# A change to a kernel

A Trainium2 kernel in raw Bass. Each change is traced through the code before it is run; then its result is given, and at the end why.

## The inputs

The reference program's inputs, by name, type and shape:

~~~text
L0_attn_x: float32 [32, 256, 128]
L0_attn_W_in: float32 [128, 512]
L0_attn_b_in: float32 [512]
L0_attn_conv_w: float32 [256, 1, 4]
L0_attn_conv_b: float32 [256]
L0_attn_W_xp: float32 [256, 32]
L0_attn_b_xp: float32 [32]
L0_attn_W_dt: float32 [256, 256]
L0_attn_b_dt: float32 [256]
L0_attn_A_log: float32 [256, 16]
L0_attn_D_skip: float32 [256]
L0_attn_W_out: float32 [256, 128]
L0_attn_b_out: float32 [128]
L0_attn_alpha: float32 [128]
L0_attn_beta: float32 [128]
L0_ffn_Wg: float32 [128, 8]
L0_ffn_W1: float32 [8, 128, 176]
L0_ffn_W2: float32 [8, 128, 176]
L0_ffn_W3: float32 [8, 176, 128]
L0_ffn_Ws1: float32 [128, 352]
L0_ffn_Ws2: float32 [128, 352]
L0_ffn_Ws3: float32 [352, 128]
~~~

## The kernel

This version passes the check below. Parts that the changes do not touch are left out, as marked.

~~~python
import math
from contextlib import ExitStack
import numpy as np
import concourse.bass as bass
from concourse import mybir
def macaron_kernel(nc, x, W_in, b_in, conv_w, conv_b, W_xp, b_xp, W_dt, b_dt, A_log, D_skip, W_out, b_out,
                   alpha, beta, Wg, W1, W2, W3, Ws1, Ws2, Ws3, out):
    F32, BF16, U32 = mybir.dt.float32, mybir.dt.bfloat16, mybir.dt.uint32
    ALU, ACT = mybir.AluOpType, mybir.ActivationFunctionType
    BATCH, LEN, C = x.shape
    E, _, H = W1.shape
    HS = Ws1.shape[1]
    DI = W_in.shape[1] // 2
    NS = A_log.shape[1]
    TAPS = conv_w.shape[2]
    P = 128
    NSEQ = 2
    TG = NSEQ * LEN
    TILES = TG // P
    G = BATCH // NSEQ
    HALVES = DI // P
    EH = E * H
    NCHUNK = -(-(EH + HS) // P)
    ECHUNK = EH // P
    LAST = EH + HS - (NCHUNK - 1) * P
    SLOTS = 2 * NS
    DI_TG = HALVES * TG
    PAD = TAPS - 1
    LN_EPS, STD_EPS = 1e-5, 1e-6
    PARTS = 3
    KP = 32 * PARTS
    ORDER = list(range(ECHUNK, NCHUNK)) + list(range(ECHUNK))
    def rows(j):
        return LAST if j == NCHUNK - 1 else P
    PLAN = {
        1: ["gate_y"], 2: ["outproj"], 3: ["x1n", "outT"], 4: ["resid_ln"], 5: ["ln_scale"], 6: ["ln_out"],
        7: ["stats1"], 8: ["norm1"], 9: ["xT1"], 10: ["logits1"], 11: ["route1"], 12: ["weights1"], 13: ["wT1"],
        14: ["stats0"], 15: ["norm0"], 16: ["yT0"], 17: ["addy0", "xT0"], 18: ["stats2", "logits0"],
        19: ["norm2", "route0"], 20: ["xT2", "weights0"], 21: ["in0"], 22: ["in1"], 23: ["conv0", "in2"],
        24: ["conv1", "in3"], 25: ["dt0"], 26: ["dt1"], 27: ["xproj"], 28: ["bcparts", "wT0"],
        29: ["delta", "bcT"], 31: ["yT1", "addy1"],
    }
    UP0, UP1 = 0, 15
    MISC_ENTRY = ["xT0", "logits0", "wT0"]
    MISC_LEAD = ["yT0", "xT2", "in0", "in1", "in2", "in3", "dt0", "dt1", "xproj", "bcT"]
    MISC_TAIL = ["outproj", "outT", "xT1", "logits1", "wT1", "yT1"]
    def enters(k):
        return not isinstance(k, int) or 0 <= k + 2 < G
    def lead(k):
        return not isinstance(k, int) or 0 <= k + 1 < G
    def scans(k):
        return not isinstance(k, int) or 0 <= k < G
    def tail(k):
        return not isinstance(k, int) or k >= 1
    def misc_list(k):
        names = (enters(k) * MISC_ENTRY) + (lead(k) * MISC_LEAD) + (tail(k) * MISC_TAIL)
        return [n for s in range(SLOTS) for n in PLAN.get(s, []) if n in names]
    def before(k, names_of):
        if isinstance(k, int):
            return sum(len(names_of(i)) for i in range(-2, k))
        return sum(len(names_of(i)) for i in range(-2, 1)) + (k - 1) * len(names_of(1))
    def turn(k, name):
        return before(k, misc_list) + misc_list(k).index(name) + 1
    def turn_last(k, name):
        after = misc_list(k - 1 if isinstance(k, int) else 0)
        return before(k, misc_list) - (len(after) - 1 - after.index(name))
    def ffn_no(k, f):
        if isinstance(k, int) and k < 1:
            return k + 1
        if isinstance(k, int) and k >= G - 1:
            return 2 * (G - 1) + (k - (G - 1))
        return 2 * k + f
    def route_no(k, step):
        return ffn_no(k, 1) if step.endswith("1") else ffn_no(k + 1, 0)
    def fcount(k, f, per, n):
        return ffn_no(k, f) * per + n
    def f_parity(k, f):
        return ffn_no(k, f) % 2 if isinstance(k, int) else f
    def up_unit(k, slot):
        if UP0 <= slot < UP0 + NCHUNK and lead(k):
            return 0, slot - UP0
        if UP1 <= slot < UP1 + NCHUNK and tail(k):
            return 1, slot - UP1
        return None
    def gate_unit(k, slot):
        return up_unit(k, slot - 1) if slot else None
    def back_unit(k, slot):
        return up_unit(k, slot - 2) if slot > 1 else None
    def iterations(engine, body):
        body(-2, 0)
        body(-1, 1)
        body(0, 0)
        with engine.Fori(1, G - 3, 2) as k:
            body(k, 1)
            body(k + 1, 0)
        for k in range(G - 3, G + 1):
            body(k, k % 2)
    ctx = ExitStack()
    with ctx:
        def sb(name, shape, dt=F32):
            return ctx.enter_context(nc.sbuf_tensor(name, shape, dt))
        def pb(name, shape=(P, TG)):
            return ctx.enter_context(nc.psum_tensor(name, list(shape), F32))
        def sem(name):
            return ctx.enter_context(nc.semaphore(name))
        XS = 4
        xres = sb("xres", [P, XS, TILES, C])
# ... lines 108 to 115 left out
        conv_w_c = sb("conv_w_c", [P, HALVES, TAPS])
# ... lines 117 to 124 left out
        alpha_b = sb("alpha_b", [P, C])
        beta_b = sb("beta_b", [P, C])
# ... lines 127 to 136 left out
        mv = [sb(f"mv{f}", [P, TILES, 2]) for f in range(2)]
        mv1 = sb("mvx", [P, 2, TILES, 2])
        rstd1 = sb("rstdx", [P, 2, TILES])
        mvr = sb("mvr", [P, TILES, 2])
        varp = sb("varp", [P, 4, TILES])
        rstd = [sb(f"rstd{f}", [P, TILES]) for f in range(2)]
        stdr = sb("stdr", [P, 3, TILES])
# ... lines 144 to 160 left out
        NSILU = 4
# ... lines 162 to 165 left out
        xin = sb("xin", [P, HALVES, NSEQ, PAD + LEN])
        conv = sb("conv", [P, HALVES, NSEQ, LEN])
        xconv = [sb(f"xconv{i}", [P, HALVES, TG]) for i in range(2)]
        zs = [sb(f"zs{i}", [P, HALVES, TG]) for i in range(2)]
        dpre = sb("dpre", [P, HALVES, TG])
        dtmp = sb("dtmp", [P, HALVES, TG])
        delta = [sb(f"delta{i}", [P, HALVES, TG]) for i in range(2)]
        du = [sb(f"du{i}", [P, HALVES, TG]) for i in range(2)]
# ... lines 174 to 176 left out
        bcparts = sb("bcparts", [P, TILES, KP], BF16)
        bcT = [sb(f"bcT{i}", [KP, TG], BF16) for i in range(2)]
        NA, NC = 4, 4
# ... lines 180 to 185 left out
        yg = sb("yg", [P, HALVES, TG])
        oT = sb("oT", [P, TG])
        rtok = sb("rtok", [P, TILES, C])
# ... lines 189 to 209 left out
        xin_ready, conv_ready, xconv_ready = sem("xin_ready"), sem("conv_ready"), sem("xconv_ready")
        zs_ready, logterm_ready, softplus_chain = sem("zs_ready"), sem("logterm_ready"), sem("softplus_chain")
        delta_ready, du_ready, bcparts_ready = sem("delta_ready"), sem("du_ready"), sem("bcparts_ready")
        decay_ready, b_full, c_full, crow_ready = sem("decay_ready"), sem("b_full"), sem("c_full"), sem("crow_ready")
        dbx_done, scan_done, prod_done, acc_done = sem("dbx_done"), sem("scan_done"), sem("prod_done"), sem("acc_done")
        yg_ready = sem("yg_ready")
        x_added = sem("x_added")
        dve_stats, dve_route, dve_conv, dve_bc, dve_fin = (sem(n) for n in (
            "dve_stats", "dve_route", "dve_conv", "dve_bc", "dve_fin"))
        class Chain:
            def __init__(self, engine, sem, per, number):
                self.engine, self.sem, self.per, self.at, self.n = engine, sem, per, number * per, 0
            def link(self, ins):
                self.n += 1
                ins.then_inc(self.sem, 1)
                self.engine.wait_ge(self.sem, self.at + self.n)
            def end(self):
                assert self.n == self.per, (self.n, self.per)
        N_CONSTS, N_MADE = 22, 19
        ROUTE_LINKS, FIN_LINKS = 13, 7
        block = ctx.enter_context(nc.Block())
        @block.sync
        def _(sp):
            def load(g, slot):
                sp.dma_start(xres[:, slot, :, :],
                             x[bass.ds(g * NSEQ, NSEQ)].rearrange("b (t p) c -> p (b t) c", p=P)).then_inc(x_loaded, 16)
            def store(g, slot, k):
                sp.wait_ge(misc_taken, turn(k, "yT1"))
                sp.wait_ge(x_loaded, 16 * min(g + XS, G) if isinstance(k, int) else 16 * (g + XS))
                sp.dma_start(out[bass.ds(g * NSEQ, NSEQ)].rearrange("b (t p) c -> p (b t) c", p=P),
                             xres[:, slot, :, :]).then_inc(x_stored, 16)
                sp.wait_ge(x_stored, 16 * (g + 1))
            for g in range(XS):
                load(g, g)
                sp.wait_ge(x_loaded, 16 * (g + 1))
            with sp.Fori(1, G - XS + 1) as k:
                store(k - 1, (k - 1) % XS, k)
                load(k - 1 + XS, (k - 1) % XS)
            for k in range(G - XS + 1, G + 1):
                store(k - 1, (k - 1) % XS, k)
        @block.gpsimd
        def _(pool):
            made = 0
            def made_one(ins):
                nonlocal made
                made += 1
                ins.then_inc(consts_made, 1)
                pool.wait_ge(consts_made, made)
            made_one(nc.gpsimd.memset(ident[:], 0.0))
            made_one(nc.gpsimd.memset(ident_bf[:], 0.0))
# ... lines 260 to 276 left out
            for q in range(PARTS):
                part = sel_w[32 * q:32 * q + 32, :, :]
                made_one(nc.gpsimd.affine_select(out=part, in_=part, compare_op=ALU.is_ge, fill=0.0, base=H - 1,
                                                 pattern=[[-P, ECHUNK], [-1, P]], channel_multiplier=H))
            def power(dst, src, exponent, ready, done, value):
                pool.wait_ge(ready, value)
                nc.gpsimd.tensor_tensor(dst, src, exponent, ALU.pow).then_inc(done, 1)
            def body(k, odd):
                for slot in range(SLOTS):
                    for step in PLAN.get(slot, []):
                        if step == "stats0" and enters(k):
                            power(rstd[0][:], varp[:, 0, :], pow_mhalf[:], var_ready[0], rstd_ready[0], k + 3)
                        elif step == "stats1" and tail(k):
                            power(rstd[1][:], varp[:, 1, :], pow_mhalf[:], var_ready[1], rstd_ready[1], k)
                        elif step == "stats2" and lead(k):
                            power(rstd1[:, 1 - odd, :], varp[:, 2, :], pow_mhalf[:], var_ready[2],
                                  rstd_ready[2], k + 2)
                        elif step == "resid_ln" and tail(k):
                            power(stdr[:, 0, :], varp[:, 3, :], pow_half[:], var_ready[3], rstd_ready[3], k)
                        elif (step == "route0" and enters(k)) or (step == "route1" and tail(k)):
                            n = route_no(k, step) + 1
                            pool.wait_ge(drop_ready, n)
                            nc.gpsimd.tensor_tensor(edrop[:], euler[:], drop[:], ALU.pow).then_inc(edrop_ready, 1)
                    if scans(k) and slot % 2 == 0:
                        s = slot // 2
                        c_all = crow[:, s % NC, :].unsqueeze(1).to_broadcast([P, HALVES, TG])
                        pool.wait_ge(scan_done, NS * k + s + 1)
                        pool.wait_ge(crow_ready, NS * k + s + 1)
                        if s == 0:
                            nc.gpsimd.tensor_tensor(yacc[odd][:], hist[:, s % 2, :, :], c_all, ALU.mult
                                                    ).then_inc(prod_done, 1)
                        else:
                            if s > 2 or not isinstance(k, int) or k > 0:
                                pool.wait_ge(acc_done, (NS - 1) * k + s - 2 + (s == 1))
                            nc.gpsimd.tensor_tensor(prod[:, s % 2, :, :], hist[:, s % 2, :, :], c_all, ALU.mult
                                                    ).then_inc(prod_done, 1)
                        if s > 1:
                            accumulate(k, odd, s - 1)
                        if s == NS - 1:
                            accumulate(k, odd, s)
            def accumulate(k, odd, s):
                pool.wait_ge(prod_done, NS * k + s + 1)
                if s > 1:
                    pool.wait_ge(acc_done, (NS - 1) * k + s - 1)
                nc.gpsimd.tensor_tensor(yacc[odd][:], yacc[odd][:], prod[:, s % 2, :, :], ALU.add
                                        ).then_inc(acc_done, 1)
            iterations(pool, body)
        @block.scalar
        def _(act):
            n_const = 0
            def const(dst, src):
                nonlocal n_const
                n_const += 1
                act.dma_start(dst, src).then_inc(consts_loaded, 16)
            with nc.allow_non_contiguous_dma(reason="small constants in column form"):
                const(a_log[:], A_log.rearrange("(h p) s -> p h s", p=P))
# ... lines 333 to 358 left out
            def take(k, name):
                act.wait_ge(misc_full, turn(k, name))
            def decays(g, par, states):
                for s in states:
                    if s >= NA or not isinstance(g, int) or g > 0:
                        act.wait_ge(scan_done, NS * g + s - NA + 1)
                    if s == 0:
                        act.wait_ge(delta_ready, g + 1)
                    for half in range(HALVES):
                        d = delta[par][:, half, :].rearrange("p (b t) -> p b t", b=NSEQ)
                        ins = nc.scalar.activation(decay[:, s % NA, half, :, 1:LEN], d[:, :, 1:LEN], ACT.Exp,
                                                   scale=a_neg[:, half, s:s + 1])
                    ins.then_inc(decay_ready, 1)
            def copy_c(g, s):
                act.wait_ge(c_full, NS * g + s + 1)
                if s >= NC or not isinstance(g, int) or g > 0:
                    act.wait_ge(prod_done, NS * g + s - NC + 1)
                nc.scalar.activation(crow[:, s % NC, :], ps_bc[:], ACT.Copy).then_inc(crow_ready, 1)
            def body(k, odd):
                nxt = 1 - odd
                for slot in range(SLOTS):
# ... lines 380 to 394 left out
                    for step in PLAN.get(slot, []):
# ... lines 396 to 423 left out
                            nc.scalar.activation(zs[nxt][:, half, :], ps_m[:], ACT.Silu,
                                                 bias=b_in_c[:, HALVES + half:HALVES + half + 1]
                                                 ).then_inc(misc_taken, 1)
                        elif step in ("conv0", "conv1") and lead(k):
                            half = int(step[4])
                            act.wait_ge(conv_ready, HALVES * (k + 1) + half + 1)
                            nc.scalar.activation(xconv[nxt][:, half, :],
                                                 conv[:, half, :, :].rearrange("p b t -> p (b t)"), ACT.Silu,
                                                 bias=conv_b_c[:, half:half + 1]).then_inc(xconv_ready, 1)
                        elif step in ("dt0", "dt1") and lead(k):
                            half = int(step[2])
# ... lines 435 to 437 left out
                            if half == HALVES - 1:
                                act.wait_ge(misc_taken, turn(k, "dt1"))
                                chain = Chain(act, softplus_chain, 2, k + 1)
                                chain.link(nc.scalar.activation(dtmp[:], dpre[:], ACT.Abs))
# ... lines 442 to 450 left out
        def _(dve):
            nc.vector.memset(xin[:, :, :, 0:PAD], 0.0).then_inc(pads_zero, 1)
            nc.vector.memset(decay[:, :, :, :, 0:1], 0.0).then_inc(pads_zero, 1)
            nc.vector.memset(wparts[:], 0.0).then_inc(pads_zero, 1)
            nc.vector.memset(bcparts[:], 0.0).then_inc(pads_zero, 1)
            dve.wait_ge(a_exped, 1)
            nc.vector.tensor_scalar(a_neg[:], a_exp[:], -1.0, None, ALU.mult).then_inc(a_ready, 1)
            nc.vector.memset(mid[:], 0.0).then_inc(pads_zero, 1)
            dve.wait_ge(consts_loaded, 16 * N_CONSTS)
            dve.wait_ge(consts_made, N_MADE)
            dve.wait_ge(pads_zero, 5)
            def plain_wait():
                dve.wait_ge(pads_zero, 5)
            def statistics(src, which, agg, signal_n, number, scale, shift):
                chain = Chain(dve, dve_stats, 2, number)
                for t in range(TILES):
                    ins = nc.vector.bn_stats(bnst[:, which, t, :], src[:, t, :])
                chain.link(ins)
                nc.vector.memset(carrier[:], 0.0)
                for t in range(TILES):
                    ins = nc.vector.bn_aggr(agg[:, t, :], bnst[:, which, t, :])
                chain.link(ins)
                chain.end()
                nc.vector.tensor_scalar(varp[:, which, :], agg[:, :, 1], scale, shift, ALU.mult, ALU.add
                                        ).then_inc(var_ready[which], 1)
            STATS = {"stats0": 0, "stats1": 1, "stats2": 2, "resid_ln": 3}
            def stats_list(k):
                there = {"stats0": enters(k), "stats1": tail(k), "stats2": lead(k), "resid_ln": tail(k)}
                return [STATS[n] for s in range(SLOTS) for n in PLAN.get(s, []) if there.get(n)]
            def stats_no(k, which):
                return before(k, stats_list) + stats_list(k).index(which)
            def normalise(dst, src, agg, inv):
                for t in range(TILES):
                    ins = nc.vector.tensor_scalar(dst[:, t, :], src[:, t, :], agg[:, t, 0:1], inv[:, t:t + 1],
                                                  ALU.subtract, ALU.mult)
                return ins
            def split(chain, whole, rem, rem2, parts, width):
                hi, md, lo = (parts[:, :, 32 * q:32 * q + width] for q in range(PARTS))
                chain.link(nc.vector.tensor_copy(hi, whole))
                chain.link(nc.vector.tensor_tensor(rem, whole, hi, ALU.subtract))
                chain.link(nc.vector.tensor_copy(md, rem))
                chain.link(nc.vector.tensor_tensor(rem2, rem, md, ALU.subtract))
                return nc.vector.tensor_copy(lo, rem2)
            route_chain = fin_chain = None
            def input_term(g, par, s):
                dve.wait_ge(b_full, NS * g + s + 1)
                if s == 0:
                    dve.wait_ge(du_ready, g + 1)
                nc.vector.tensor_tensor(dbx[:, s % 2, :, :], du[par][:],
                                        ps_bc[:].unsqueeze(1).to_broadcast([P, HALVES, TG]), ALU.mult
                                        ).then_inc(dbx_done, 1)
            def body(k, odd):
                nonlocal route_chain, fin_chain
                nxt = 1 - odd
                entering, ahead, behind = (k + 2) % XS, (k + 1) % XS, (k - 1) % XS if tail(k) else 0
                for slot in range(SLOTS):
                    d = gate_unit(k, slot)
                    if d is not None:
# ... lines 509 to 515 left out
                        if j >= ECHUNK:
                            if not isinstance(n, int) or n >= NSILU:
                                dve.wait_ge(down_done, n - NSILU + 1)
                            nc.vector.tensor_tensor(gated[0:r, place, :], silu[0:r, place, :], ps_h2[pos % 2][0:r, :],
                                                    ALU.mult).then_inc(gate_done, 1)
                        else:
                            nc.vector.tensor_tensor(mid[:, pos % 2, :], silu[:, place, :], ps_h2[pos % 2][:], ALU.mult
# ... lines 523 to 528 left out
                    if scans(k) and slot % 2 == 0:
# ... lines 530 to 534 left out
                        nc.vector.tensor_tensor_scan(hist[:, s % 2, :, :].rearrange("p h t -> p (h t)"),
                                                     decay[:, s % NA, :, :, :].rearrange("p h b t -> p (h b t)"),
                                                     dbx[:, s % 2, :, :].rearrange("p h t -> p (h t)"), 0.0,
                                                     ALU.mult, ALU.add).then_inc(scan_done, 1)
                    if d is not None and j < ECHUNK:
                        dve.wait_ge(mid_done, fcount(k, f, ECHUNK, pos - (NCHUNK - ECHUNK) + 1))
# ... lines 541 to 545 left out
                    for step in PLAN.get(slot, []):
                        if step == "stats0" and enters(k):
                            plain_wait()
                            dve.wait_ge(x_loaded, 16 * (k + 3))
                            statistics(xres[:, entering, :, :], 0, mv[0], 0, stats_no(k, 0), 1.0, LN_EPS)
                        elif step == "stats1" and tail(k):
                            plain_wait()
                            dve.wait_ge(x_added, k)
                            statistics(xres[:, behind, :, :], 1, mv[1], 1, stats_no(k, 1), 1.0, LN_EPS)
                        elif step == "stats2" and lead(k):
                            plain_wait()
                            dve.wait_ge(misc_taken, turn(k, "yT0"))
                            statistics(xres[:, ahead, :, :], 2, mv1[:, nxt, :, :], 2, stats_no(k, 2), 1.0, LN_EPS)
                        elif step == "norm0" and enters(k):
                            dve.wait_ge(rstd_ready[0], k + 3)
                            normalise(xn[0], xres[:, entering, :, :], mv[0], rstd[0]).then_inc(norm_ready[0], 1)
                        elif step == "norm1" and tail(k):
                            dve.wait_ge(rstd_ready[1], k)
                            normalise(xn[1], xres[:, behind, :, :], mv[1], rstd[1]).then_inc(norm_ready[1], 1)
                        elif step == "norm2" and lead(k):
                            dve.wait_ge(rstd_ready[2], k + 2)
# ... lines 567 to 609 left out
                            xr = xres[:, behind if f else ahead, :, :].rearrange("p t c -> p (t c)")
                            nc.vector.scalar_tensor_tensor(xr, ps_m[:], 0.5, xr, ALU.mult, ALU.add
                                                           ).then_inc(misc_taken, 1)
                        elif step in ("conv0", "conv1") and lead(k):
                            half = int(step[4])
                            acc = conv[:, half, :, :]
                            dve.wait_ge(misc_taken, turn(k, f"in{half}"))
                            chain = Chain(dve, dve_conv, TAPS - 1, HALVES * (k + 1) + half)
                            ins = nc.vector.tensor_scalar(acc, xin[:, half, :, 0:LEN], conv_w_c[:, half, 0:1], None,
                                                          ALU.mult)
                            for tap in range(1, TAPS):
                                chain.link(ins)
                                ins = nc.vector.scalar_tensor_tensor(acc, xin[:, half, :, tap:tap + LEN],
                                                                     conv_w_c[:, half, tap:tap + 1], acc,
                                                                     ALU.mult, ALU.add)
                            chain.end()
                            ins.then_inc(conv_ready, 1)
                        elif step == "delta" and lead(k):
                            dve.wait_ge(logterm_ready, k + 2)
                            nc.vector.scalar_tensor_tensor(delta[nxt][:], dpre[:], 0.0, dtmp[:], ALU.max, ALU.add
                                                           ).then_inc(delta_ready, 1)
                            dve.wait_ge(delta_ready, k + 2)
                            nc.vector.tensor_tensor(du[nxt][:], delta[nxt][:], xconv[nxt][:], ALU.mult
                                                    ).then_inc(du_ready, 1)
                        elif step == "bcparts" and lead(k):
                            dve.wait_ge(misc_full, turn(k, "xproj"))
                            nc.vector.tensor_tensor(
                                bc[:], ps_m[:, 0:TILES * 2 * NS].rearrange("p (t n) -> p t n", t=TILES),
                                b_xp_b[:].unsqueeze(1).to_broadcast([P, TILES, 2 * NS]), ALU.add
                            ).then_inc(misc_taken, 1)
                            dve.wait_ge(misc_taken, turn(k, "xproj"))
                            chain = Chain(dve, dve_bc, 4, k + 1)
                            split(chain, bc[:], bcrem[:], bcrem2[:], bcparts, 2 * NS).then_inc(bcparts_ready, 1)
                            chain.end()
                        elif step == "gate_y" and tail(k):
# ... lines 645 to 647 left out
                                ins = nc.vector.scalar_tensor_tensor(yg[:, half, :], xconv[nxt][:, half, :],
                                                                     d_c[:, half:half + 1], yacc[nxt][:, half, :],
                                                                     ALU.mult, ALU.add)
                            chain.link(ins)
                            nc.vector.tensor_tensor(yg[:], yg[:], zs[nxt][:], ALU.mult).then_inc(yg_ready, 1)
                            fin_chain = chain
                        elif step == "x1n" and tail(k):
                            normalise(rtok, xres[:, behind, :, :], mv1[:, nxt, :, :], rstd1[:, nxt, :]
                                      ).then_inc(dve_fin, 1)
                            fin_chain.n += 1
                            dve.wait_ge(dve_fin, fin_chain.at + fin_chain.n)
                        elif step == "resid_ln" and tail(k):
                            dve.wait_ge(misc_full, turn(k, "outT"))
                            r2 = rtok[:].rearrange("p t c -> p (t c)")
                            nc.vector.tensor_tensor(r2, r2, ps_m[:], ALU.add).then_inc(misc_taken, 1)
                            plain_wait()
                            dve.wait_ge(misc_taken, turn(k, "outT"))
                            statistics(rtok, 3, mvr, 3, stats_no(k, 3), C / (C - 1), 0.0)
                        elif step == "ln_scale" and tail(k):
                            chain = fin_chain
                            dve.wait_ge(rstd_ready[3], k)
                            chain.link(nc.vector.tensor_scalar(stdr[:, 1, :], stdr[:, 0, :], STD_EPS, None, ALU.add))
                            chain.link(nc.vector.reciprocal(stdr[:, 2, :], stdr[:, 1, :]))
                            chain.link(normalise(rtok, rtok, mvr, stdr[:, 2, :]))
                            chain.link(nc.vector.tensor_tensor(rtok[:], rtok[:],
                                                               alpha_b[:].unsqueeze(1).to_broadcast([P, TILES, C]),
                                                               ALU.mult))
                            chain.link(nc.vector.tensor_tensor(rtok[:], rtok[:],
                                                               beta_b[:].unsqueeze(1).to_broadcast([P, TILES, C]),
                                                               ALU.add))
                            chain.end()
                        elif step == "ln_out" and tail(k):
                            nc.vector.tensor_tensor(xres[:, behind, :, :], xres[:, behind, :, :], rtok[:], ALU.add
                                                    ).then_inc(x_added, 1)
            iterations(dve, body)
        @block.tensor
        def _(pe):
            pe.wait_ge(consts_loaded, 16 * N_CONSTS)
            pe.wait_ge(consts_made, N_MADE)
            def claim(k, name):
                n = turn(k, name) - 1
                if not isinstance(n, int) or n > 0:
                    pe.wait_ge(misc_taken, n)
            def to_rows(src, width, idn, dst):
                for t in range(TILES):
                    ins = nc.tensor.transpose(dst[0:width, t * P:(t + 1) * P], src[:, t, :] if len(src.shape) == 3
                                              else src[:, t * P:(t + 1) * P], idn[:])
                return ins
            def row_c(g, par, s):
                if s or not isinstance(g, int) or g > 0:
                    pe.wait_ge(dbx_done, NS * g + s)
                nc.tensor.matmul(ps_bc[:], sel_bc[:, NS + s, :], bcT[par][:], start=True, stop=True
                                 ).then_inc(c_full, 1)
            def row_b(g, par, s):
                pe.wait_ge(crow_ready, NS * g + s + 1)
                nc.tensor.matmul(ps_bc[:], sel_bc[:, s, :], bcT[par][:], start=True, stop=True).then_inc(b_full, 1)
            def body(k, odd):
                nxt = 1 - odd
                for slot in range(SLOTS):
                    if slot == SLOTS - 2 and lead(k):
                        pe.wait_ge(misc_taken, turn(k, "bcT"))
                        row_c(k + 1, nxt, 0)
                    elif slot == SLOTS - 1 and lead(k):
# ... lines 711 to 714 left out
                    if g is not None and ORDER[g[1]] < ECHUNK:
                        f, pos = g
                        if ORDER[pos] == 0:
                            pe.wait_ge(misc_taken, turn(k, "wT1") if f else turn_last(k, "wT0"))
                        pe.wait_ge(gate_done, fcount(k, f, NCHUNK, pos))
                        nc.tensor.matmul(ps_wb[:], sel_w[:, ORDER[pos], :], wT[f][:], start=True, stop=True
                                         ).then_inc(wb_full, 1)
                    u = up_unit(k, slot)
                    if u is not None:
# ... lines 724 to 727 left out
                        if pos == 0:
                            pe.wait_ge(misc_taken, turn(k, "xT1") if f else turn_last(k, "xT0"))
                        if not isinstance(n, int) or n >= 2:
                            pe.wait_ge(silu_done, n - 1)
                        nc.tensor.matmul(ps_h1[pos % 2][0:r, :], up_w[:, 0, j * P:j * P + r], xnT[f][:],
                                         start=True, stop=True).then_inc(h1_full, 1)
                    d = back_unit(k, slot)
                    if d is not None:
                        fd, posd = d
                        jd = ORDER[posd]
                        rd = rows(jd)
                        pe.wait_ge(gate_done, fcount(k, fd, NCHUNK, posd + 1))
                        if posd == 0 and (not isinstance(k, int) or k >= 0):
                            pe.wait_ge(y_taken, ffn_no(k, fd))
                        nc.tensor.matmul(ps_y[:], down_w[0:rd, jd, :], gated[0:rd, (posd + NCHUNK * f_parity(k, fd)) % NSILU, :], start=(posd == 0),
                                         stop=(posd == NCHUNK - 1)).then_inc(down_done, 1)
                    if u is not None:
                        if not isinstance(n, int) or n >= 2:
                            pe.wait_ge(gate_done, n - 1)
                        nc.tensor.matmul(ps_h2[pos % 2][0:r, :], up_w[:, 1, j * P:j * P + r], xnT[f][:],
                                         start=True, stop=True).then_inc(h2_full, 1)
                    for step in PLAN.get(slot, []):
                        if step == "xT0" and enters(k) or step == "xT1" and tail(k) or step == "xT2" and lead(k):
                            f = int(step[2])
                            pe.wait_ge(norm_ready[f], (k + 3, k, k + 2)[f])
                            claim(k, step)
                            to_rows(xn[f], P, ident, ps_m).then_inc(misc_full, 1)
# ... lines 755 to 761 left out
                        elif step == "wT0" and enters(k) or step == "wT1" and tail(k):
                            pe.wait_ge(wparts_ready, route_no(k, step) + 1)
                            claim(k, step)
                            to_rows(wparts, KP, ident_bf, ps_m[:, 0:TG // 2].bitcast(BF16)).then_inc(misc_full, 1)
                        elif step == "bcT" and lead(k):
                            pe.wait_ge(bcparts_ready, k + 2)
                            claim(k, step)
                            to_rows(bcparts, KP, ident_bf, ps_m[:, 0:TG // 2].bitcast(BF16)).then_inc(misc_full, 1)
                        elif step == "yT0" and lead(k) or step == "yT1" and tail(k):
                            f = int(step[2])
                            pe.wait_ge(y_taken, ffn_no(k, f) + 1)
                            claim(k, step)
                            to_rows(yT[f], P, ident, ps_m).then_inc(misc_full, 1)
# ... lines 775 to 779 left out
                        elif step in ("dt0", "dt1") and lead(k):
                            c = int(step[2])
                            pe.wait_ge(xconv_ready, HALVES * (k + 2))
                            claim(k, step)
                            for half in range(HALVES):
                                ins = nc.tensor.matmul(ps_m[:], w_dt[:, half, c * P:(c + 1) * P],
                                                       xconv[nxt][:, half, :], start=(half == 0),
                                                       stop=(half == HALVES - 1))
                            ins.then_inc(misc_full, 1)
                        elif step == "xproj" and lead(k):
                            claim(k, step)
                            for t in range(TILES):
                                for half in range(HALVES):
                                    ins = nc.tensor.matmul(ps_m[:, t * 2 * NS:(t + 1) * 2 * NS],
# ... lines 794 to 796 left out
                        elif step == "outproj" and tail(k):
                            pe.wait_ge(yg_ready, k)
                            claim(k, step)
                            for half in range(HALVES):
# ... lines 801 to 807 left out
_INS = ["x", "W_in", "b_in", "conv_w", "conv_b", "W_xp", "b_xp", "W_dt", "b_dt", "A_log", "D_skip", "W_out", "b_out",
        "alpha", "beta"]
_FFN = ["Wg", "W1", "W2", "W3", "Ws1", "Ws2", "Ws3"]
def kernel(**inputs):
# ... lines 812 to 815 left out
    for name in [f"L0_attn_{n}" for n in _INS] + [f"L0_ffn_{n}" for n in _FFN]:
        a = np.ascontiguousarray(inputs[name])
        arrays[name] = a
        args.append(nc.dram_tensor(name, a.shape, mybir.dt.from_np(a.dtype), kind="ExternalInput").ap())
    shape = arrays["L0_attn_x"].shape
    out = nc.dram_tensor("out", shape, mybir.dt.float32, kind="ExternalOutput").ap()
# ... lines 822 to 825 left out
~~~

## The check

Each version is built for the chip and then run in the instruction-level simulator with its race detector on. The run must end, and the outputs must be finite and agree with the reference within bounds. A version can fail by a data race, a semaphore race, a deadlock, NaN or inf, wrong values, a read of memory that it has not written, or a refusal by the build. The simulator fills memory that was never written with NaN and refuses most reads of bytes that still belong to an earlier tile.

## Change 1, to the kernel above

~~~diff
--- before.py
+++ after.py
@@ -33,12 +33,12 @@
     def rows(j):
         return LAST if j == NCHUNK - 1 else P
     PLAN = {
-        1: ["gate_y"], 2: ["outproj"], 3: ["x1n", "outT"], 4: ["resid_ln"], 5: ["ln_scale"], 6: ["ln_out"],
-        7: ["stats1"], 8: ["norm1"], 9: ["xT1"], 10: ["logits1"], 11: ["route1"], 12: ["weights1"], 13: ["wT1"],
-        14: ["stats0"], 15: ["norm0"], 16: ["yT0"], 17: ["addy0", "xT0"], 18: ["stats2", "logits0"],
-        19: ["norm2", "route0"], 20: ["xT2", "weights0"], 21: ["in0"], 22: ["in1"], 23: ["conv0", "in2"],
-        24: ["conv1", "in3"], 25: ["dt0"], 26: ["dt1"], 27: ["xproj"], 28: ["bcparts", "wT0"],
-        29: ["delta", "bcT"], 31: ["yT1", "addy1"],
+        1: ["gate_y"], 2: ["x1n", "outproj"], 4: ["outT", "resid"], 5: ["stats3"], 7: ["ln_norm"], 8: ["stats0"],
+        9: ["norm0"], 10: ["stats1"], 11: ["norm1"], 12: ["xT1"], 13: ["logits1"], 14: ["route1", "xT0"],
+        15: ["weights1"], 16: ["yT0", "addy0", "wT1"], 17: ["stats2"], 18: ["norm2", "logits0"],
+        19: ["route0", "xT2"], 20: ["in0", "weights0"], 21: ["in1", "conv0a"], 22: ["in2", "conv0b"],
+        23: ["in3", "conv1a"], 24: ["wT0", "conv1b"], 25: ["xproj"], 26: ["bcparts", "dt0"], 27: ["dt1"],
+        28: ["bcT"], 29: ["delta"], 31: ["yT1", "addy1"],
     }
     UP0, UP1 = 0, 15
     MISC_ENTRY = ["xT0", "logits0", "wT0"]
@@ -212,8 +212,9 @@
         delta_ready, du_ready, bcparts_ready = sem("delta_ready"), sem("du_ready"), sem("bcparts_ready")
         decay_ready, b_full, c_full, crow_ready = sem("decay_ready"), sem("b_full"), sem("c_full"), sem("crow_ready")
         dbx_done, scan_done, prod_done, acc_done = sem("dbx_done"), sem("scan_done"), sem("prod_done"), sem("acc_done")
-        yg_ready = sem("yg_ready")
-        x_added = sem("x_added")
+        ysum_ready, yg_ready = sem("ysum_ready"), sem("yg_ready")
+        ln_ready, ln_scaled, ln_shifted = sem("ln_ready"), sem("ln_scaled"), sem("ln_shifted")
+        mamba_added = sem("mamba_added")
         dve_stats, dve_route, dve_conv, dve_bc, dve_fin = (sem(n) for n in (
             "dve_stats", "dve_route", "dve_conv", "dve_bc", "dve_fin"))
         class Chain:
@@ -226,7 +227,7 @@
             def end(self):
                 assert self.n == self.per, (self.n, self.per)
         N_CONSTS, N_MADE = 22, 19
-        ROUTE_LINKS, FIN_LINKS = 13, 7
+        ROUTE_LINKS, FIN_LINKS = 13, 3
         block = ctx.enter_context(nc.Block())
         @block.sync
         def _(sp):
@@ -282,6 +283,8 @@
                 pool.wait_ge(ready, value)
                 nc.gpsimd.tensor_tensor(dst, src, exponent, ALU.pow).then_inc(done, 1)
             def body(k, odd):
+                nxt = 1 - odd
+                behind = (k - 1) % XS if tail(k) else 0
                 for slot in range(SLOTS):
                     for step in PLAN.get(slot, []):
                         if step == "stats0" and enters(k):
@@ -291,12 +294,29 @@
                         elif step == "stats2" and lead(k):
                             power(rstd1[:, 1 - odd, :], varp[:, 2, :], pow_mhalf[:], var_ready[2],
                                   rstd_ready[2], k + 2)
-                        elif step == "resid_ln" and tail(k):
+                        elif step == "stats3" and tail(k):
                             power(stdr[:, 0, :], varp[:, 3, :], pow_half[:], var_ready[3], rstd_ready[3], k)
                         elif (step == "route0" and enters(k)) or (step == "route1" and tail(k)):
                             n = route_no(k, step) + 1
                             pool.wait_ge(drop_ready, n)
                             nc.gpsimd.tensor_tensor(edrop[:], euler[:], drop[:], ALU.pow).then_inc(edrop_ready, 1)
+                        elif step == "gate_y" and tail(k):
+                            pool.wait_ge(ysum_ready, k)
+                            nc.gpsimd.tensor_tensor(yg[:], yg[:], zs[nxt][:], ALU.mult).then_inc(yg_ready, 1)
+                        elif step == "delta" and lead(k):
+                            pool.wait_ge(delta_ready, k + 2)
+                            nc.gpsimd.tensor_tensor(du[nxt][:], delta[nxt][:], xconv[nxt][:], ALU.mult
+                                                    ).then_inc(du_ready, 1)
+                        elif step == "ln_norm" and tail(k):
+                            pool.wait_ge(ln_ready, k)
+                            nc.gpsimd.tensor_tensor(rtok[:], rtok[:], alpha_b[:].unsqueeze(1).to_broadcast(
+                                [P, TILES, C]), ALU.mult).then_inc(ln_scaled, 1)
+                            pool.wait_ge(ln_scaled, k)
+                            nc.gpsimd.tensor_tensor(rtok[:], rtok[:], beta_b[:].unsqueeze(1).to_broadcast(
+                                [P, TILES, C]), ALU.add).then_inc(ln_shifted, 1)
+                            pool.wait_ge(ln_shifted, k)
+                            nc.gpsimd.tensor_tensor(xres[:, behind, :, :], xres[:, behind, :, :], rtok[:], ALU.add
+                                                    ).then_inc(mamba_added, 1)
                     if scans(k) and slot % 2 == 0:
                         s = slot // 2
                         c_all = crow[:, s % NC, :].unsqueeze(1).to_broadcast([P, HALVES, TG])
@@ -424,7 +444,7 @@
                             nc.scalar.activation(zs[nxt][:, half, :], ps_m[:], ACT.Silu,
                                                  bias=b_in_c[:, HALVES + half:HALVES + half + 1]
                                                  ).then_inc(misc_taken, 1)
-                        elif step in ("conv0", "conv1") and lead(k):
+                        elif step in ("conv0b", "conv1b") and lead(k):
                             half = int(step[4])
                             act.wait_ge(conv_ready, HALVES * (k + 1) + half + 1)
                             nc.scalar.activation(xconv[nxt][:, half, :],
@@ -461,7 +481,7 @@
             dve.wait_ge(pads_zero, 5)
             def plain_wait():
                 dve.wait_ge(pads_zero, 5)
-            def statistics(src, which, agg, signal_n, number, scale, shift):
+            def statistics(src, which, agg, number, scale, shift):
                 chain = Chain(dve, dve_stats, 2, number)
                 for t in range(TILES):
                     ins = nc.vector.bn_stats(bnst[:, which, t, :], src[:, t, :])
@@ -473,9 +493,9 @@
                 chain.end()
                 nc.vector.tensor_scalar(varp[:, which, :], agg[:, :, 1], scale, shift, ALU.mult, ALU.add
                                         ).then_inc(var_ready[which], 1)
-            STATS = {"stats0": 0, "stats1": 1, "stats2": 2, "resid_ln": 3}
+            STATS = {"stats0": 0, "stats1": 1, "stats2": 2, "stats3": 3}
             def stats_list(k):
-                there = {"stats0": enters(k), "stats1": tail(k), "stats2": lead(k), "resid_ln": tail(k)}
+                there = {"stats0": enters(k), "stats1": tail(k), "stats2": lead(k), "stats3": tail(k)}
                 return [STATS[n] for s in range(SLOTS) for n in PLAN.get(s, []) if there.get(n)]
             def stats_no(k, which):
                 return before(k, stats_list) + stats_list(k).index(which)
@@ -491,7 +511,7 @@
                 chain.link(nc.vector.tensor_copy(md, rem))
                 chain.link(nc.vector.tensor_tensor(rem2, rem, md, ALU.subtract))
                 return nc.vector.tensor_copy(lo, rem2)
-            route_chain = fin_chain = None
+            route_chain = fin_chain = conv_chain = conv_last = None
             def input_term(g, par, s):
                 dve.wait_ge(b_full, NS * g + s + 1)
                 if s == 0:
@@ -500,7 +520,7 @@
                                         ps_bc[:].unsqueeze(1).to_broadcast([P, HALVES, TG]), ALU.mult
                                         ).then_inc(dbx_done, 1)
             def body(k, odd):
-                nonlocal route_chain, fin_chain
+                nonlocal route_chain, fin_chain, conv_chain, conv_last
                 nxt = 1 - odd
                 entering, ahead, behind = (k + 2) % XS, (k + 1) % XS, (k - 1) % XS if tail(k) else 0
                 for slot in range(SLOTS):
@@ -547,15 +567,15 @@
                         if step == "stats0" and enters(k):
                             plain_wait()
                             dve.wait_ge(x_loaded, 16 * (k + 3))
-                            statistics(xres[:, entering, :, :], 0, mv[0], 0, stats_no(k, 0), 1.0, LN_EPS)
+                            statistics(xres[:, entering, :, :], 0, mv[0], stats_no(k, 0), 1.0, LN_EPS)
                         elif step == "stats1" and tail(k):
                             plain_wait()
-                            dve.wait_ge(x_added, k)
-                            statistics(xres[:, behind, :, :], 1, mv[1], 1, stats_no(k, 1), 1.0, LN_EPS)
+                            dve.wait_ge(mamba_added, k)
+                            statistics(xres[:, behind, :, :], 1, mv[1], stats_no(k, 1), 1.0, LN_EPS)
                         elif step == "stats2" and lead(k):
                             plain_wait()
                             dve.wait_ge(misc_taken, turn(k, "yT0"))
-                            statistics(xres[:, ahead, :, :], 2, mv1[:, nxt, :, :], 2, stats_no(k, 2), 1.0, LN_EPS)
+                            statistics(xres[:, ahead, :, :], 2, mv1[:, nxt, :, :], stats_no(k, 2), 1.0, LN_EPS)
                         elif step == "norm0" and enters(k):
                             dve.wait_ge(rstd_ready[0], k + 3)
                             normalise(xn[0], xres[:, entering, :, :], mv[0], rstd[0]).then_inc(norm_ready[0], 1)
@@ -610,27 +630,29 @@
                             xr = xres[:, behind if f else ahead, :, :].rearrange("p t c -> p (t c)")
                             nc.vector.scalar_tensor_tensor(xr, ps_m[:], 0.5, xr, ALU.mult, ALU.add
                                                            ).then_inc(misc_taken, 1)
-                        elif step in ("conv0", "conv1") and lead(k):
+                        elif step in ("conv0a", "conv1a") and lead(k):
                             half = int(step[4])
                             acc = conv[:, half, :, :]
                             dve.wait_ge(misc_taken, turn(k, f"in{half}"))
-                            chain = Chain(dve, dve_conv, TAPS - 1, HALVES * (k + 1) + half)
-                            ins = nc.vector.tensor_scalar(acc, xin[:, half, :, 0:LEN], conv_w_c[:, half, 0:1], None,
-                                                          ALU.mult)
-                            for tap in range(1, TAPS):
-                                chain.link(ins)
-                                ins = nc.vector.scalar_tensor_tensor(acc, xin[:, half, :, tap:tap + LEN],
-                                                                     conv_w_c[:, half, tap:tap + 1], acc,
-                                                                     ALU.mult, ALU.add)
-                            chain.end()
-                            ins.then_inc(conv_ready, 1)
+                            conv_chain = Chain(dve, dve_conv, TAPS - 1, HALVES * (k + 1) + half)
+                            conv_chain.link(nc.vector.tensor_scalar(acc, xin[:, half, :, 0:LEN],
+                                                                    conv_w_c[:, half, 0:1], None, ALU.mult))
+                            conv_last = nc.vector.scalar_tensor_tensor(acc, xin[:, half, :, 1:1 + LEN],
+                                                                       conv_w_c[:, half, 1:2], acc, ALU.mult, ALU.add)
+                        elif step in ("conv0b", "conv1b") and lead(k):
+                            half = int(step[4])
+                            acc = conv[:, half, :, :]
+                            for tap in range(2, TAPS):
+                                conv_chain.link(conv_last)
+                                conv_last = nc.vector.scalar_tensor_tensor(acc, xin[:, half, :, tap:tap + LEN],
+                                                                           conv_w_c[:, half, tap:tap + 1], acc,
+                                                                           ALU.mult, ALU.add)
+                            conv_chain.end()
+                            conv_last.then_inc(conv_ready, 1)
                         elif step == "delta" and lead(k):
                             dve.wait_ge(logterm_ready, k + 2)
                             nc.vector.scalar_tensor_tensor(delta[nxt][:], dpre[:], 0.0, dtmp[:], ALU.max, ALU.add
                                                            ).then_inc(delta_ready, 1)
-                            dve.wait_ge(delta_ready, k + 2)
-                            nc.vector.tensor_tensor(du[nxt][:], delta[nxt][:], xconv[nxt][:], ALU.mult
-                                                    ).then_inc(du_ready, 1)
                         elif step == "bcparts" and lead(k):
                             dve.wait_ge(misc_full, turn(k, "xproj"))
                             nc.vector.tensor_tensor(
@@ -648,37 +670,26 @@
                                 ins = nc.vector.scalar_tensor_tensor(yg[:, half, :], xconv[nxt][:, half, :],
                                                                      d_c[:, half:half + 1], yacc[nxt][:, half, :],
                                                                      ALU.mult, ALU.add)
-                            chain.link(ins)
-                            nc.vector.tensor_tensor(yg[:], yg[:], zs[nxt][:], ALU.mult).then_inc(yg_ready, 1)
+                            ins.then_inc(ysum_ready, 1)
                             fin_chain = chain
                         elif step == "x1n" and tail(k):
-                            normalise(rtok, xres[:, behind, :, :], mv1[:, nxt, :, :], rstd1[:, nxt, :]
-                                      ).then_inc(dve_fin, 1)
-                            fin_chain.n += 1
-                            dve.wait_ge(dve_fin, fin_chain.at + fin_chain.n)
-                        elif step == "resid_ln" and tail(k):
+                            fin_chain.link(normalise(rtok, xres[:, behind, :, :], mv1[:, nxt, :, :],
+                                                     rstd1[:, nxt, :]))
+                        elif step == "resid" and tail(k):
                             dve.wait_ge(misc_full, turn(k, "outT"))
                             r2 = rtok[:].rearrange("p t c -> p (t c)")
                             nc.vector.tensor_tensor(r2, r2, ps_m[:], ALU.add).then_inc(misc_taken, 1)
+                        elif step == "stats3" and tail(k):
                             plain_wait()
                             dve.wait_ge(misc_taken, turn(k, "outT"))
-                            statistics(rtok, 3, mvr, 3, stats_no(k, 3), C / (C - 1), 0.0)
-                        elif step == "ln_scale" and tail(k):
+                            statistics(rtok, 3, mvr, stats_no(k, 3), C / (C - 1), 0.0)
+                        elif step == "ln_norm" and tail(k):
                             chain = fin_chain
                             dve.wait_ge(rstd_ready[3], k)
                             chain.link(nc.vector.tensor_scalar(stdr[:, 1, :], stdr[:, 0, :], STD_EPS, None, ALU.add))
                             chain.link(nc.vector.reciprocal(stdr[:, 2, :], stdr[:, 1, :]))
-                            chain.link(normalise(rtok, rtok, mvr, stdr[:, 2, :]))
-                            chain.link(nc.vector.tensor_tensor(rtok[:], rtok[:],
-                                                               alpha_b[:].unsqueeze(1).to_broadcast([P, TILES, C]),
-                                                               ALU.mult))
-                            chain.link(nc.vector.tensor_tensor(rtok[:], rtok[:],
-                                                               beta_b[:].unsqueeze(1).to_broadcast([P, TILES, C]),
-                                                               ALU.add))
                             chain.end()
-                        elif step == "ln_out" and tail(k):
-                            nc.vector.tensor_tensor(xres[:, behind, :, :], xres[:, behind, :, :], rtok[:], ALU.add
-                                                    ).then_inc(x_added, 1)
+                            normalise(rtok, rtok, mvr, stdr[:, 2, :]).then_inc(ln_ready, 1)
             iterations(dve, body)
         @block.tensor
         def _(pe):
~~~

### Trace

1. Hunks in order.
 - PLAN: nearly every step moves. `xproj` goes to slot 25, `dt0` to 26, `dt1` to 27, `wT0` to 24. The conv steps split into a/b, and `resid_ln` splits into `resid` and `stats3`.
 - Semaphores: `x_added` is removed; `ysum_ready`, `ln_ready`, `ln_scaled`, `ln_shifted`, `mamba_added` are added.
 - FIN_LINKS goes from 7 to 3.
 - Pool body: gains the `yg` multiply, the `du` multiply, and the alpha, beta and residual ops on `rtok` and `xres`.
 - Scalar: the SiLU into `xconv` now runs at `conv0b`/`conv1b`.
 - Vector: `statistics` loses an argument; `conv` is split over two slots; `du`, the `yg` multiply and three LN ops leave.
 - Tensor: no hunk.

2. `Chain` counts. Does `fin_chain.end()` see 3? `x1n` links once, and `ln_norm` links the add and the reciprocal: 1+2 = 3. The old 7 was 1 (gate_y) + 1 (x1n) + 5, so the constant agrees. For conv, `conv0a` links once; with TAPS = 4, `conv0b` links at taps 2 and 3, giving 3 = TAPS-1. Both close. All five callers of `statistics`, as printed, number four and drop `signal_n`, so the call signature agrees as well.

3. `yg` on Pool. Vector writes `yg` and does `ins.then_inc(ysum_ready, 1)`; Pool does `pool.wait_ge(ysum_ready, k)`, with k = 1 the first tail trip and the first increment. `yg` is SBUF, legal for GpSimd. Is `zs[nxt]` overwritten at `in2` (slot 22) before Pool reads it? The PE `outproj` does `pe.wait_ge(yg_ready, k)` at slot 2, and `in2` comes from later PE work through `misc_full`. That closes it. Next trip's write of `yg` follows `resid`, which waited for `outT`, itself later than `outproj` on PE.

4. `du` on Pool. It waits `delta_ready` k+2. At k = -1 that is 1, the first increment. Vector reads `du` after `dve.wait_ge(du_ready, g + 1)`, with g = 0 giving 1. The old contents of `du[nxt]` were last read by Vector in the previous group, before the `delta` increment that Pool waits on. `xconv[nxt]` half 1 was written before the Pool read, since `dt1` and `logterm_ready` sit between. Closed.

5. LN ops on Pool. `ln_ready`, `ln_scaled`, `ln_shifted` each rise once per tail trip and are waited at k. The Trainium skill page "GPSIMD Engine Reference" warns that consecutive Pool instructions are not ordered across its cores; here each dependent pair has a wait. `stats1` waits `mamba_added` k at slot 10, after `ln_norm` at 7. The next `x1n` write of `rtok` comes after that wait on Vector.

6. Moved `xT0` at slot 14. Could Scalar overwrite `xnT[0]` while FFN 0 up matmuls still read it? They end at slot NCHUNK-1, which cannot exceed 14 because `UP1` is 15. They are issued before the step section, and the Trainium skill page "TensorE: Matmul & The Clock Gate" states that matmuls start and complete in program order. The transposes' `misc_full` therefore covers those reads.

7. Moved `wT1` at slot 16. PE waits `turn(k, "wT1")` at the gate unit where `ORDER[pos] == 0`, pos = NCHUNK-ECHUNK. With HS > 0 that is at least 1, so the gate slot is at least 17, later than slot 16. No self-wait.

8. `turn_last(k, "wT0")` with symbolic k uses `misc_list(0)`, which lacks `yT1`. Names after `wT0` are xproj, dt0, dt1, bcT: 4, where the true list of k-1 has 5 once k-1 is at least 1. The wait then asks for one more turn (xproj), still in the previous trip and reached. For `xT0` two tail names (wT1, yT1) are then missing, so it asks for two more, also reached.

9. Moved `xproj`. The old PE order was dt0 (25), dt1 (26), xproj (27). The only printed PE wait for `xconv` is in the dt branch: `pe.wait_ge(xconv_ready, HALVES * (k + 2))`. The xproj branch reads `claim(k, step)` and then goes directly into the loops over `t` and `half`. In the old plan it inherited dt0's wait by coming later on the same queue. In the new plan xproj is at 25 and dt0 at 26, so that wait comes after it. The matmul operands are partly left out; the `half` loop with `ps_m[:, t * 2 * NS:...]` and the later B/C rows match a projection of `xconv`, the only step feeding `bc`.

10. Does some other wait cover it? `claim(k, "xproj")` waits for turn-1 of xproj, which is `wT0`. Slot 24 is `["wT0", "conv1b"]`: the taker of `wT0` (branch left out, Scalar or Vector) does it before its own `conv1b` work. Scalar's half 1 SiLU first waits `conv_ready`, for HALVES*(k+1)+2, raised by Vector's last tap in `conv1b`. Nothing in the taking of `wT0` depends on this SiLU.

11. In a middle trip, PE at slot 25 might also wait `crow_ready` for `row_b`, and the Scalar copy that raises it might follow the SiLU; those slot lines are left out. Test k = -1 instead. `scans(-1)` is false, so no scan-time rows are needed. `tail(-1)` is false, so no FFN 1 unit exists, and FFN 0 units are over well before slot 25. `lead(-1)` and `enters(-1)` are true. What stands before xproj on PE is wT0's `wparts_ready` wait and the claim, neither raised by `conv1b`. odd = 1, nxt = 0: PE may read `xconv[0][:, 1, :]` while Vector is still at taps 2 and 3 and Scalar has not run SiLU. `xconv_ready` should be 2 there and nothing requires it.

12. Other reordered items. `dt0` claims after `bcparts` has taken xproj at slot 26 on Vector, with no dependence back on dt0: no cycle. `dpre` is rewritten a trip later, after Vector's `bcparts`, which follows the previous `delta` on Vector. `conv0a` at 21 needs in0 taken at 20, and `conv1a` at 23 needs in1 taken at 21. These close.

13. Weighing. The added Pool work is fenced throughout. The forecast fault is the PE read of `xconv` in `xproj`, unordered against Scalar's SiLU write of half 1, first met in trip k = -1. The missing order exists on every schedule. If the read wins, the bytes are also unwritten, and the version could fail by a read of memory that it has not written.

Verdict before the run: it fails with a data race (chance of passing: 5 in 100).

### Result

The version failed with a data race.

~~~text
RaceCondition: Single-core race (core 0)
READ(xconv0) without proper synchronization with prior op WRITE(xconv0) which is Activation instruction #49, but this READ is only synchronized with Activation instructions through #48.
Prior Instruction I-1206 : ACT Activation wait:S[conv_ready]>=2 out=[dt.float32@xconv0_set+512:[[1024, 128], [1, 512]]] in=[dt.float32@conv_set+512:[[1024, 128], [1, 512]], dt.float32@conv_b_c_set+1:[[2, 128], [1, 1]], 1, 0] func=ActivationFunctionType.Silu  update:S[xconv_ready]++1
Current Instruction I-6578 :  PE Matmult out=[dt.float32@ps_m_set:[[512, 128], [1, 32]]] in=[dt.float32@w_xp_set+32:[[64, 128], [1, 32]], dt.float32@xconv0_set+512:[[1024, 128], [1, 128]]] start_tensor_calc=False stop_tensor_calc=True tile_size=(128, 128) tile_position=(0, 0) 
~~~

## Trying a fix

Steps 9 to 11 of the trace found this fault. Activation's I-1206 is the half 1 SiLU (offset 512, "conv_ready" at 2); PE's I-6578 is an "xproj" matmul. #49 is that write, #48 the last covered. "xproj" needs its own "xconv_ready" wait; "dt0" keeps its.

~~~diff
--- before.py
+++ after.py
@@ -799,4 +799,5 @@
                             ins.then_inc(misc_full, 1)
                         elif step == "xproj" and lead(k):
+                            pe.wait_ge(xconv_ready, HALVES * (k + 2))
                             claim(k, step)
                             for t in range(TILES):
~~~

In trip -1 the wait asks for 2, which only the SiLU of half 1 raises, so both halves precede the reads. PE at slot 25 now waits for work of slot 24, as "dt0" at slot 25 did before the change, so a deadlock is unlikely. No count changes. The main risk is a second fault in the moved steps, whose branches are partly left out. Chance of passing: 82 in 100.

The patched version passed the check.

The pass confirms that the one wait closes the reported race and that no later fault fails the check, though the patched version was not run on a chip. The patch cures the fault: it orders the reads of half 1 after their write and keeps the change's moved slots and Pool work. The one legal overlap that it gives up is small: the first `xproj` matmul, for half 0, now also waits for half 1. The waits in `dt0` and `dt1` now repeat it.

## Why change 1 failed

The deciding rule, from the message and the code, is that a PE read needs a wait, its own or an earlier one on PE's queue, that covers the Activation write. Before the change these lines were protected by PE's queue order, since `dt0` had already waited there. The new wait is a cure, since the increment rides on the writing instruction.

A chip could be harmed too: the Trainium skill's big-picture page says the engines run in parallel and order only through semaphores, so stale or partial `xconv` could enter the product (not run).

The trace in hindsight. The forecast before the first run was right, for the right cause. Steps 9 and 11 decided it, with the lost `dt0` wait and the trip k = -1.

Step 2 is false in "All five callers of `statistics`": there are four, `stats0` to `stats3`, as its own sentence then says. Step 1's "nearly every step moves" is loose: nine steps, `gate_y` and `delta` among them, keep their slots.

Step 9 inferred the operands from left-out lines; the message settles them as `w_xp` and `xconv0`. Step 10 rested on the left-out taker of `wT0`; the message confirms that no order reached the write. Step 11 left the middle trip open because of unseen slot lines, and the failing run does not show that trip.

The patched version keeps all of change 1's Pool work and moved slots, and adds only this wait; its pass supports the closures in steps 3 to 8 and 12 in the simulator.

To carry over. When a schedule table moves a step ahead of another on the same engine, list the waits the moved step relied on only because the other came first. Test them in the first trip that runs the step; here that trip lacks the scan work that might hide the gap.
